# A change to a kernel

A Trainium2 kernel in raw Bass. Each change is traced through the code before it is run; then its result is given, and at the end why.

## The inputs

From the reference program:

~~~python
kernel_name = 'mk_vit_tower_cls_d1_tok_img4096_r4_efc593'
~~~

The reference program's inputs, by name, type and shape:

~~~text
x: float32 [64, 128, 64, 2]
cls_tok: float32 [1, 1, 1024]
L0_tok_log_dt: float32 [128]
L0_tok_B: float32 [128, 64, 2]
L0_tok_inv_A_real: float32 [128, 64]
L0_tok_A_imag: float32 [128, 64]
L0_attn_w_down: float32 [128, 1024]
L0_attn_b_down: float32 [128]
L0_attn_w_up: float32 [1024, 128]
L0_attn_b_up: float32 [1024]
L0_attn_gate1: float32 []
L0_attn_hy_in_w: float32 [552, 128]
L0_attn_hy_conv_w: float32 [288, 1, 7]
L0_attn_hy_conv_b: float32 [288]
L0_attn_hy_dt_bias: float32 [4]
L0_attn_hy_A_log: float32 [4]
L0_attn_hy_D: float32 [4]
L0_attn_hy_fcD_w: float32 [4, 256]
L0_attn_hy_norm_w: float32 [256]
L0_attn_hy_out_w: float32 [128, 256]
L0_ffn_base_W: float32 [1024, 1024]
L0_ffn_base_b: float32 [1024]
L0_ffn_router_W: float32 [15, 1024]
L0_ffn_router_b: float32 [15]
L0_ffn_A: float32 [8, 16, 1024]
L0_ffn_B: float32 [8, 1024, 16]
L0_ffn_expert_map: int32 [15]
~~~

## The kernel

This version passes the check below. Parts that the changes do not touch are left out, as marked.

~~~python
from contextlib import ExitStack
import numpy as np
import concourse.bass as bass
from concourse import mybir
F32 = mybir.dt.float32
F32R = mybir.dt.float32r
I32 = mybir.dt.int32
ALU = mybir.AluOpType
ACT = mybir.ActivationFunctionType
AX = mybir.AxisListType
P = 128
PI = float(np.pi)
# ... lines 13 to 20 left out
    def after(self, eng, n, j=None):
# ... lines 22 to 25 left out
def build(nc, x, cls_tok, log_dt, tok_B, inv_A_real, A_imag, w_down, b_down, w_up, b_up, gate1, in_w,
# ... lines 27 to 35 left out
    TAPS = conv_w.shape[2]
# ... lines 37 to 42 left out
    TILES = pairs + 1
    CLS = pairs
    with ExitStack() as keep:
# ... lines 46 to 62 left out
        earlier = sb("earlier", [P, P], F32R)
# ... lines 64 to 91 left out
        U = sb("U", [P, 2, 2, P])
        banks = [keep.enter_context(nc.psum_tensor(f"bank{i}", [P, 512], F32)) for i in range(8)]
        with ExitStack() as tmp:
# ... lines 95 to 224 left out
            def _(pool):
# ... lines 226 to 260 left out
                pool.memset(U[:, :, :, :], 0.0)
# ... lines 262 to 588 left out
        bX, bY, bZ = banks[5], banks[6], banks[7]
        FC0 = 4 * CS + 16
        NCONV, NDT, NSM = 2 * (TAPS - 1), 13, 8
        per = dict(cls_in=(1, 16), xswap=1, xt=1, xtc=1, wr=1, wi=2, wsum=1, v1=1, v2=1, vsum=1,
                   km=2, hev=4, st1=4, rs1=1, sd1=1, nm1=1, xh1=1, tt=1, tr1=2, xte=2, down=1, gelu=1,
                   pin=3, xms=1, conv0=4, conv=NCONV, cbm=TAPS - 1, cbc=TAPS - 1, dtc=NDT, asp=2, edt=1, xs=3, sz=1, trx=1, gram=1, xse=1,
                   rf=2, rb=2, seg=1, ex=1, g4=2, dd=1, nf=1, nb=1, ns=1, mm=1, xd=1, yy=1, y1=1, yz=1, sq=2,
                   ms=1, rs=1, yn=2, tyn=1, yte=1, outp=1, u2=1, gt=1, gth=1, gtl=1,
                   fetched=(2, 16), upb=(1, 16), baseb=(1, 16), up=2, h1=2, st2=4, rs2=1, nm2=1, xh2=1, tr2=2, xhi=2, xlo=2,
                   rt=1, sm=NSM, se=1, hw=1, trh=1, hwe=1, hwl=1, o=2, fin=2)
        S = {}
# ... lines 600 to 613 left out
        def inc(ins, name):
            ins.then_inc(S[name].sem, S[name].unit)
        def wait(eng, n, **at):
            for name, j in at.items():
                S[name].after(eng, n, j)
# ... lines 619 to 637 left out
        with nc.Block() as block:
            @block.sync
            def _(sp):
                def body(i, p):
# ... lines 642 to 651 left out
                    if active(i, 3, TILES):
# ... lines 653 to 656 left out
                        wait(sp, i - 4, gt=1)
# ... lines 658 to 660 left out
                    if active(i, 0, TILES):
# ... lines 662 to 664 left out
                        sp.dma_start(dst[:, HID:HID + P], U[:, p, 0, :]).then_inc(carry[p], 16)
# ... lines 666 to 694 left out
            def _(pool):
                def body(i, p):
                    A, A1, D, E = active(i, 0, CLS), active(i, 0, TILES), active(i, 4, TILES), active(i, 5, TILES)
                    H, G = active(i, 1, TILES + 2), active(i, 2, TILES + 2)
                    q, r, td, te = i - 1, i - 2, i - 4, i - 5
# ... lines 700 to 724 left out
                    def gram_back():
                        if G:
# ... lines 727 to 731 left out
                    def skip():
                        if G:
# ... lines 734 to 737 left out
                    def root_y():
                        if G:
# ... lines 740 to 758 left out
                    def bias_up():
                        if D:
                            wait(pool, td, fetched=2)
# ... lines 762 to 769 left out
                    def root_2():
                        if D:
                            wait(pool, td, st2=4)
                            wait(pool, td - 1, xh2=1)
# ... lines 774 to 809 left out
            def _(act):
                def copy(dst, src, name, scale=1.0):
                    inc(act.activation(dst, src, ACT.Copy, scale=scale), name)
                def body(i, p):
                    A, A1 = active(i, 0, CLS), active(i, 0, TILES)
                    D, E = active(i, 4, TILES), active(i, 5, TILES)
                    H, G = active(i, 1, TILES + 2), active(i, 2, TILES + 2)
                    q, r, td, te = i - 1, i - 2, i - 4, i - 5
                    def conv_first(c):
                        if H:
                            wait(act, q, pin=1 if c < 2 else 2)
                            wait(act, q - 1, trx=1, gram=1)
                            if c < 2:
                                src = bX[:, :].rearrange("p (c g t) -> p c g t", c=2, g=4)[:, c]
                                inc(act.activation(CX[:, c], src, ACT.Identity, bias=cb[:, c:c + 1],
                                                   scale=cw[:, c, TAPS - 1:TAPS]), "conv0")
                            else:
                                src = bY[0:BCP, 0:256].rearrange("p (g t) -> p g t", g=4)
                                inc(act.activation(CB[:, :, :], src, ACT.Identity, bias=cbb[:, 0:1],
                                                   scale=cwb[:, TAPS - 1:TAPS]), "conv0")
                    def keep_bc():
                        if H:
                            wait(act, q, pin=2)
                            wait(act, q - 1, cbm=TAPS - 1)
                            copy(CR[:, :, :], bY[0:BCP, 0:256].rearrange("p (g t) -> p g t", g=4), "conv0")
                    def scale_bc(s):
                        if H:
                            wait(act, q, conv0=4)
                            if s > 3:
                                wait(act, q, cbc=s - 3)
                            else:
                                wait(act, q - 1, cbc=TAPS - 1)
                            k = TAPS - 1 - s
                            copy(CM[:, s % 3, :, 0:CS], CR[:, :, :], "cbm", scale=cwb[:, k:k + 1])
                    def norm_y(a):
                        if G:
                            wait(act, r, rs=1)
                            ya = v3(XD[:, :, :].rearrange("p a b -> p (a b)"), 256)[:, a, :]
                            inc(act.activation(ya, ya, ACT.Copy, scale=RS[:, a:a + 1]), "yn")
                    def norm_1():
                        if A1:
                            wait(act, i, nm1=1, rs1=1)
                            wait(act, i - 1, tr1=2)
                            inc(act.activation(H0[:, :], T[:, p, :], ACT.Identity, bias=NM1[:, 0:1], scale=RS1[:, 0:1]), "xh1")
                    def norm_2():
                        if D:
                            wait(act, td, nm2=1, rs2=1, h1=2)
                            inc(act.activation(T2[:, :], HB[:, p, :], ACT.Identity, bias=NM2[:, 0:1], scale=RS2[:, 0:1]), "xh2")
                    def gated_hi():
                        if D:
                            wait(act, td, gt=1)
                            wait(act, td - 1, up=2)
                            copy(GTS[:, 0, :], GT[:, :], "gth")
                    def keep_x():
                        if A:
                            wait(act, i, xt=1)
                            wait(act, i - 1, wr=1, wi=2)
                            copy(XTC[:, :, :, :].rearrange("p a b c -> p (a b c)"), bK[:, 0:256], "xtc")
                    def keep_xs():
                        if G:
                            wait(act, r, trx=1)
                            wait(act, r - 1, xd=1)
                            copy(XS[:, :], bX[:, :], "xse")
                    def exp_decays():
                        if G:
                            wait(act, r, seg=1)
                            inc(act.activation(EX[:, :, :].rearrange("p a b -> p (a b)"), bZ[:, :], ACT.Exp), "ex")
                    def keep_h(b, h):
                        if A:
                            wait(act, i, km=b + 1)
                            wait(act, i - 2, xh1=1)
                            wait_carry(act, i - 2, p)
                            copy(T[CS * b:CS * (b + 1), p, HALF * h:HALF * (h + 1)], bK[CS * h:CS * (h + 1), :], "hev")
                    def exp_router():
                        if E:
                            wait(act, te, sm=2)
                            wait(act, te - 1, sm=NSM)
                            inc(act.activation(EL[:, :], LG[:, :], ACT.Exp, bias=NM[:, 0:1], accum_out=SE[:, 0:1]), "se")
                    def squares(a):
                        if G:
                            wait(act, r, yz=1)
                            wait(act, r - 1, ms=1)
                            if a:
                                wait(act, r, sq=1)
                            inc(act.activation(SQ[:, :], v3(XD[:, :, :].rearrange("p a b -> p (a b)"), 256)[:, a, :],
                                               ACT.Square, accum_out=SSQ[:, a:a + 1]), "sq")
                    def keep_y():
                        if G:
# ... lines 898 to 903 stand in the diff
                            wait(act, te - 1, o=2)
                            copy(HWS[:, 0, :], bR[:, 256:384], "hwe", scale=2.0)
                    def exp_dt():
                        if H:
                            wait(act, q, dtc=2)
                            inc(act.activation(SP16["u"][:, :, :, :], SP16["a"][:, :, :, :], ACT.Exp), "edt")
                    def silu_z():
                        if H:
                            wait(act, q, pin=3)
                            wait(act, r, yz=1)
                            inc(act.activation(SZ[:, :], bZ[:, :], ACT.Silu), "sz")
                    def keep_turned(g):
                        if A1:
                            wait(act, i, tr1=g + 1)
                            wait(act, i - 1, down=1)
                            copy(XHT[:, 4 * g:4 * g + 4, :], v3(bT[:, :], P), "xte")
                    def silu_x():
                        if H:
                            wait(act, q, conv=NCONV)
                            cx = CX[:, :, :, :].rearrange("p a b c -> p (a b c)")
                            inc(act.activation(cx, cx, ACT.Silu), "xs")
                    def silu_bc(k):
                        if H:
                            wait(act, q, cbc=TAPS - 1)
                            wait(act, r, gram=1)
                            n = slice(32 * k, 32 * k + DST)
                            inc(act.activation((BT, CT)[k][:, :], CB[n, :, :].rearrange("p b c -> p (b c)"), ACT.Silu), "xs")
                    def split_hi(g):
                        if D:
                            wait(act, td, tr2=g + 1)
                            wait(act, td - 2, o=2)
                            copy(XHI[:, p, 4 * g:4 * g + 4, :], v3(bT[:, :], P), "xhi")
                    def gelu():
                        if A1:
                            wait(act, i, down=1)
                            wait(act, i - 2, pin=3)
                            wait_carry(act, i - 2, p)
                            inc(act.activation(U[:, p, 0, :], bK[:, 0:P], ACT.Gelu, bias=bdn[:, 0:1]), "gelu")
                    keep_x()
                    keep_xs()
                    exp_decays()
                    keep_h(0, 0)
                    keep_h(0, 1)
                    squares(0)
                    squares(1)
                    conv_first(0)
                    conv_first(1)
                    norm_y(0)
                    norm_y(1)
                    keep_h(1, 0)
# ... lines 954 to 959 stand in the diff
                    scale_bc(1)
                    exp_dt()
                    scale_bc(2)
                    scale_bc(3)
                    norm_1()
                    scale_bc(4)
                    scale_bc(5)
                    scale_bc(6)
                    keep_turned(0)
                    silu_z()
                    keep_w()
                    norm_2()
                    keep_turned(1)
                    silu_x()
                    split_hi(0)
                    silu_bc(0)
                    silu_bc(1)
                    split_hi(1)
                    gelu()
                iterations(act, body)
            @block.vector
            def _(dve):
                TT, TS, STT = dve.tensor_tensor, dve.tensor_scalar, dve.scalar_tensor_tensor
                def body(i, p):
                    A, A1 = active(i, 0, CLS), active(i, 0, TILES)
                    D, E = active(i, 4, TILES), active(i, 5, TILES)
                    H, G = active(i, 1, TILES + 2), active(i, 2, TILES + 2)
                    q, r, td, te = i - 1, i - 2, i - 4, i - 5
                    xd = XD[:, :, :].rearrange("p a b -> p (a b)")
                    def conv(s, c):
                        if H:
                            if s == 1:
                                wait(dve, q, conv0=2)
                            else:
                                wait(dve, q, conv=2 * (s - 2) + c + 1)
                            src = bX[:, :].rearrange("p (c g t) -> p c g t", c=2, g=4)[:, c]
                            k = TAPS - 1 - s
                            inc(STT(CX[:, c, :, s:CS], src[:, :, 0:CS - s], cw[:, c, k:k + 1], CX[:, c, :, s:CS],
                                    ALU.mult, ALU.add), "conv")
                    def softplus(j):
                        if not H:
                            return
                        f = {n: t[:, :, :, :] for n, t in SP16.items()}
                        if j > 0:
                            wait(dve, q, dtc=j)
                        if j == 0:
                            wait(dve, q, conv0=4)
                            wait(dve, q - 1, nb=1)
                            ins = TT(f["x"], bY[:, 256:272].rearrange("p (a d h) -> p d a h", a=2, d=2),
                                     dtb[:, :].unsqueeze(1).unsqueeze(1).broadcast_to([P, 2, 2, NH]), ALU.add)
                        elif j == 1:
                            wait(dve, q - 1, edt=1)
                            ins = STT(f["a"], f["x"], -1.0, f["x"], ALU.mult, ALU.min)
                        elif j == 2:
                            wait(dve, q, edt=1)
                            ins = TS(f["z"], f["u"], 2.0, None, ALU.add)
                        elif j == 3:
                            ins = dve.reciprocal(f["w"], f["z"])
                        elif j == 4:
                            ins = TT(f["z"], f["u"], f["w"], ALU.mult)
                        elif j == 5:
                            ins = TT(f["w"], f["z"], f["z"], ALU.mult)
                        elif j == 6:
                            ins = TS(f["p"], f["w"], LOG1P[4], None, ALU.mult)
                        elif j < 10:
                            ins = STT(f["p"], f["p"], LOG1P[10 - j], f["w"], ALU.add, ALU.mult)
                        elif j == 10:
                            ins = STT(f["p"], f["p"], LOG1P[0], f["z"], ALU.add, ALU.mult)
                        elif j == 11:
                            wait(dve, q - 1, nb=1)
                            ins = STT(f["dt"], f["x"], 0.0, f["p"], ALU.max, ALU.add)
                        elif j == 12:
                            ins = TT(f["aa"], f["dt"],
                                     negA[:, :].unsqueeze(1).unsqueeze(1).broadcast_to([P, 2, 2, NH]), ALU.mult)
                        inc(ins, "dtc")
                    def kernel_p():
                        if A:
                            wait_x(dve, i, p)
                            wait(dve, i - 1, km=2)
                            inc(TT(VB[:, :, :, :], TB[:, p, :, TP].unsqueeze(2).broadcast_to([P, 2, 16, 16]),
                                   TB[:, p, :, TJR].unsqueeze(3).broadcast_to([P, 2, 16, 16]), ALU.mult), "v1")
                    def kernel_sum():
                        if A:
                            wait(dve, i, v2=1, v1=1)
                            inc(TT(VB[:, :, :, :], VB[:, :, :, :], V2[:, :, :, :], ALU.add), "vsum")
                    def shift_real():
                        if A:
                            wait(dve, i, xtc=1)
                            wait(dve, i - 1, km=2)
                            inc(TT(W[:, :, 1:4, :], XTC[:, 0, :, :].unsqueeze(2).broadcast_to([P, 2, 3, CS]),
                                   TB[:, p, :, TSR].unsqueeze(3).broadcast_to([P, 2, 3, CS]), ALU.mult), "wr")
                    def shift_sum():
                        if A:
                            wait(dve, i, wi=1, wr=1)
                            inc(TT(W[:, :, 1:4, :], W[:, :, 1:4, :], WI[:, :, :, :], ALU.add), "wsum")
                    def gram(d):
                        if G:
                            wait(dve, r, gram=1)
                            wait(dve, r - 1, nb=1, nf=1)
                            gr = bY[:, 0:2 * CS].rearrange("p (a c) -> p a c", a=2)
                            if d == 0:
                                ins = TT(GF[:, :, 1:CS], gr[:, :, 0:CS - 1],
                                         m_lt[:, 1:CS].unsqueeze(1).broadcast_to([P, 2, CS - 1]), ALU.mult)
                            else:
                                ins = TT(GB[:, :, 0:CS - 1], gr[:, :, 1:CS],
                                         m_gt[:, 0:CS - 1].unsqueeze(1).broadcast_to([P, 2, CS - 1]), ALU.mult)
                            inc(ins, "g4")
                    def skip_scale():
                        if G:
                            wait(dve, r, gram=1)
                            wait(dve, r - 1, xd=1)
                            inc(TT(DD[:, :].rearrange("p (a h) -> p a h", a=2), v3(bY[:, FC0:FC0 + 2 * NH], NH),
                                   Dbc[:, :].unsqueeze(1).broadcast_to([P, 2, NH]), ALU.add), "dd")
                    def gram_forth():
                        if G:
                            wait(dve, r, g4=2)
                            wait(dve, r - 1, outp=1, mm=1)
                            dtF = SP16["dt"][:, 0, :, :].unsqueeze(3).broadcast_to([P, 2, NH, CS])
                            inc(TT(NF[:, :, :].rearrange("p (a h) t -> p a h t", a=2),
                                   GF[:, :, :].unsqueeze(2).broadcast_to([P, 2, NH, CS]), dtF, ALU.mult), "nf")
                    def gram_sum():
                        if G:
                            wait(dve, r, nf=1, nb=1)
                            inc(TT(NF[:, :, :], NF[:, :, :], NB[:, :, :], ALU.add), "ns")
                    def mix_matrix():
                        if G:
                            wait(dve, r, ns=1, ex=1)
                            wait(dve, r - 1, yy=1)
                            inc(TT(Mt[:, :, :], NF[:, :, :], EX[:, :, :], ALU.mult), "mm")
                    def add_skip():
                        if G:
                            wait(dve, r, yy=1, xd=1)
                            inc(TT(xd, bX[:, :], xd, ALU.add), "y1")
                    def times_z():
                        if G:
                            wait(dve, r, y1=1, sz=1)
                            inc(TT(xd, xd, SZ[:, :], ALU.mult), "yz")
                    def mean_square():
                        if G:
                            wait(dve, r, sq=2)
                            wait(dve, r - 1, rs=1)
                            inc(TS(MS[:, :], SSQ[:, :], 1.0 / DIN, EPS, ALU.mult, ALU.add), "ms")
                    def gated_lo():
                        if D:
                            wait(dve, td, gth=1)
                            inc(TT(GTS[:, 1, :], GT[:, :], GTS[:, 0, :].bitcast(F32), ALU.subtract), "gtl")
                    def weighted_lo():
# ... lines 1107 to 1117 stand in the diff
                        if j:
                            wait(dve, te, sm=j)
                        if j == 0:
                            wait(dve, te, rt=1)
                            wait(dve, te - 1, se=1)
                            inc(TT(LG[:, :], bR[:, P:P + NR], rbias[:, :], ALU.add), "sm")
                        elif j == 1:
                            wait(dve, te - 1, se=1)
                            inc(dve.tensor_reduce(NM[:, :], LG[:, :], AX.X, ALU.max, negate=True), "sm")
                        elif j == 2:
                            wait(dve, te, se=1)
                            inc(dve.reciprocal(RE[:, :], SE[:, :]), "sm")
                        elif j == 3:
                            apart(dve)
                            inc(dve.max(P8[:, :], EL[:, :]), "sm")
                        elif j == 4:
                            apart(dve)
                            inc(dve.match_replace(PQ[:, :], P8[:, :], EL[:, :], 0.0), "sm")
                        elif j == 5:
                            inc(TT(PQ[:, :], EL[:, :], PQ[:, :], ALU.subtract), "sm")
                        elif j == 6:
                            inc(TT(PW[:, :, :], onehot[:, :, :], PQ[:, :].unsqueeze(1).broadcast_to([P, NE, NR]),
                                   ALU.mult), "sm")
                        elif j == 7:
                            inc(dve.tensor_reduce(WE[:, :], PW[:, :, :], AX.X, ALU.add), "sm")
                        elif j == 8:
                            wait(dve, te - 1, trh=1)
                            inc(STT(HW[:, :].rearrange("p (e r) -> p e r", e=NE), bR[:, 0:P].rearrange("p (e r) -> p e r", e=NE),
                                    RE[:, 0:1], WE[:, :].unsqueeze(2).broadcast_to([P, NE, RK]), ALU.mult, ALU.mult), "hw")
                    def stats_1(j):
                        if not A1:
                            return
                        if j < 2:
                            if isinstance(i, int) and i == CLS:
                                dve.wait_ge(S["cls_in"].sem, 16)
                            else:
                                wait(dve, i, hev=4)
                            inc(dve.bn_stats(ST1[:, j, :], T[:, p, HALF * j:HALF * (j + 1)]), "st1")
                        elif j == 2:
                            wait(dve, i, st1=2)
                            wait(dve, i - 1, nm1=1)
                            apart(dve)
                            inc(dve.bn_aggr(MV1[:, :], ST1[:, :, :].rearrange("p a b -> p (a b)")), "st1")
                        else:
                            wait(dve, i, st1=3)
                            inc(TS(VE1[:, :], MV1[:, 1:2], EPS, None, ALU.add), "st1")
                    def shift_1():
                        if A1:
                            wait(dve, i, rs1=1)
                            wait(dve, i - 1, xh1=1, tt=1)
                            inc(STT(NM1[:, :], MV1[:, 0:1], -1.0, RS1[:, 0:1], ALU.mult, ALU.mult), "nm1")
                    def gated_a():
                        if D:
                            wait(dve, td, fetched=2)
                            inc(TS(XM[:, :], XM[:, :], al1[:, 0:1], None, ALU.mult), "xms")
                    def gated_b():
                        if D:
                            wait(dve, td, xms=1)
                            wait(dve, r, outp=1)
                            wait(dve, td - 1, gth=1, gtl=1)
                            inc(STT(GT[:, :], bY[:, P:2 * P], be1[:, 0:1], XM[:, :], ALU.mult, ALU.add), "gt")
                    def residual(h):
                        if D:
                            wait(dve, td, up=h + 1, upb=1)
                            wait_stored(dve, td - 2, p)
                            c = slice(HALF * h, HALF * (h + 1))
                            inc(TT(HB[:, p, c], bT[:, :], T2[:, c], ALU.add), "h1")
                    def stats_2(j):
                        if not D:
                            return
                        if j < 2:
                            wait(dve, td, h1=j + 1)
                            inc(dve.bn_stats(ST2[:, j, :], HB[:, p, HALF * j:HALF * (j + 1)]), "st2")
                        elif j == 2:
                            wait(dve, td, st2=2)
                            apart(dve)
                            inc(dve.bn_aggr(MV2[:, :], ST2[:, :, :].rearrange("p a b -> p (a b)")), "st2")
                        else:
                            wait(dve, td, st2=3)
                            inc(TS(VE2[:, :], MV2[:, 1:2], EPS, None, ALU.add), "st2")
                    def shift_2():
                        if D:
                            wait(dve, td, rs2=1)
                            wait(dve, td - 1, xh2=1)
                            inc(STT(NM2[:, :], MV2[:, 0:1], -1.0, RS2[:, 0:1], ALU.mult, ALU.mult), "nm2")
                    def split_lo(g):
                        if D:
                            wait(dve, td, xhi=g + 1)
                            wait(dve, td - 2, o=2)
                            ks = slice(4 * g, 4 * g + 4)
                            inc(TT(XLO[:, p, ks, :], v3(bT[:, :], P), XHI[:, p, ks, :].bitcast(F32), ALU.subtract), "xlo")
                    def decays_forth(part):
                        if H:
                            wait(dve, q, asp=part + 1)
                            wait(dve, r, seg=1)
                            inc(TT(RF[:, part, :, :], m_lt[:, :].unsqueeze(1).broadcast_to([P, 2 * NH, CS]),
                                   decays(0, part), ALU.mult), "rf")
                    def split_decays(part):
                        if H:
                            if part == 0:
                                wait(dve, q, dtc=NDT)
                                wait(dve, r, rb=2, rf=2)
                                inc(dve.tensor_copy(AS[:, 0], SP16["aa"][:, :, :, :]), "asp")
                            else:
                                wait(dve, q, asp=1)
                                inc(TT(AS[:, 1], SP16["aa"][:, :, :, :], AS[:, 0].bitcast(F32), ALU.subtract), "asp")
                    def final(h):
                        if E:
                            wait(dve, te, o=h + 1, baseb=1)
                            c = slice(HALF * h, HALF * (h + 1))
                            inc(TT(HB[:, 1 - p, c], bO[h][:, :], HB[:, 1 - p, c], ALU.add), "fin")
                    kernel_p()
                    gram(0)
                    gram(1)
                    kernel_sum()
                    gram_forth()
                    gram_sum()
                    mix_matrix()
                    shift_real()
                    skip_scale()
                    shift_sum()
                    add_skip()
                    times_z()
                    mean_square()
                    conv(1, 0)
                    conv(1, 1)
                    conv(2, 0)
                    conv(2, 1)
                    conv(3, 0)
                    conv(3, 1)
                    stats_1(0)
                    gated_a()
# ... lines 1250 to 1256 stand in the diff
                    router(2)
                    gated_lo()
                    stats_1(3)
                    router(3)
                    conv(4, 1)
                    conv(5, 0)
                    router(4)
                    router(5)
                    softplus(0)
                    softplus(1)
                    residual(0)
                    router(6)
                    softplus(2)
                    shift_1()
                    softplus(3)
                    router(7)
                    stats_2(0)
                    residual(1)
                    softplus(4)
                    stats_2(1)
                    softplus(5)
                    softplus(6)
                    conv(5, 1)
                    stats_2(2)
                    softplus(7)
                    softplus(8)
                    router(8)
                    softplus(9)
                    softplus(10)
                    softplus(11)
                    stats_2(3)
                    conv(6, 0)
                    softplus(12)
                    shift_2()
                    conv(6, 1)
                    split_decays(0)
                    weighted_lo()
                    split_decays(1)
                    decays_forth(0)
                    decays_forth(1)
                    split_lo(0)
                    final(0)
                    final(1)
                    split_lo(1)
                iterations(dve, body)
            @block.tensor
            def _(pe):
                mm, tr = pe.matmul, pe.transpose
                def body(i, p):
                    A, A1 = active(i, 0, CLS), active(i, 0, TILES)
                    D, E = active(i, 4, TILES), active(i, 5, TILES)
                    H, G = active(i, 1, TILES + 2), active(i, 2, TILES + 2)
                    q, r, td, te = i - 1, i - 2, i - 4, i - 5
                    u = U[:, 1 - p, :, :].rearrange("p a t -> p (a t)")
                    def ffn(c0, c1, bank, ks, last=None):
                        for k in ks:
                            for n, (xs_, ws) in enumerate(((XHI, w_hi), (XHI, w_lo), (XLO, w_hi))):
                                ins = mm(bank[:, 0:c1 - c0], xs_[:, 1 - p, k, :], ws[:, k, c0:c1],
                                         start=(k == 0 and n == 0), stop=(last == k and n == 2))
                        return ins
                    def route(a, b):
                        if E:
                            if a == 0:
                                wait(pe, te, xlo=2)
                                wait(pe, te - 1, hwl=1)
                            ins = ffn(HID, FW, bR, range(a, b), last=KC - 1)
                            if b == KC:
                                inc(ins, "rt")
                    def bases(h, a, b):
                        if E:
                            if a == 0:
                                wait(pe, te, xlo=2)
                                wait(pe, te - 1, fin=h + 1)
                            ffn(HALF * h, HALF * (h + 1), bO[h], range(a, b))
                    def turn_h():
                        if E:
                            wait(pe, te, hw=1)
                            inc(tr(bR[:, 256:256 + P], HW[:, :], ident[:, :]), "trh")
                    def lora(h):
                        if E:
# ... lines 1337 to 1341 left out
                    def up(h):
                        if D:
                            if h == 0:
                                wait(pe, td, gtl=1)
                                bT_free(UP)
                            else:
                                wait(pe, td, h1=1)
# ... lines 1349 to 1352 left out
                    def turn_d(g):
                        if D:
                            if g == 0:
                                wait(pe, td, xh2=1)
                                bT_free(TURN_D)
                            else:
                                wait(pe, td, xlo=1)
# ... lines 1360 to 1372 left out
                    def bT_free(user):
                        if user == TURN_D:
                            wait(pe, min(i, CLS) if isinstance(i, int) else i, xte=2)
                            wait(pe, td, h1=2)
                        elif user == TURN_A:
                            if D:
                                wait(pe, td, h1=2)
                            wait(pe, td - 1, xlo=2)
                        else:
                            wait(pe, td - 1, xlo=2)
# ... lines 1383 to 1408 left out
                    def project_x():
                        if H:
# ... lines 1411 to 1414 left out
                            inc(ins, "pin")
                    def project_bc():
                        if H:
                            wait(pe, min(q, TILES - 1) if isinstance(i, int) else q, gelu=1)
                            wait(pe, r, u2=1)
                            wait(pe, td, gt=1)
                            for a in range(2):
                                mm(bY[:, 256 + 8 * a:264 + 8 * a], U[:, 1 - p, a, :], wbc[:, BCP:BCP + 2 * NH],
                                   start=True, stop=True)
                            inc(mm(bY[0:BCP, 0:256], wbc[:, 0:BCP], u, start=True, stop=True), "pin")
                    def project_z():
                        if H:
                            u_ready()
                            wait(pe, r, yte=1)
                            for a in range(2):
                                ins = mm(bZ[:, 256 * a:256 * (a + 1)], U[:, 1 - p, a, :], wz[:, :], start=True, stop=True)
                            inc(ins, "pin")
                    def u_ready():
                        wait(pe, min(q, TILES - 1) if isinstance(i, int) else q, gelu=1)
                        wait(pe, r - 1, u2=1)
                    def turn_xs():
                        if G:
# ... lines 1437 to 1442 left out
                    def grams():
                        if G:
                            wait(pe, r, dtc=1, xs=3, conv=NCONV)
                            for a in range(2):
                                for c in range(2):
                                    mm(bY[:, FC0 + NH * a:FC0 + NH * (a + 1)],
                                       CX[:, c, 2 * a:2 * a + 2, :].rearrange("p g t -> p (g t)"),
                                       fcT[:, c, :], start=(c == 0), stop=(c == 1))
                            for a in range(2):
                                for b in range(2):
                                    c = slice(P * a + CS * b, P * a + CS * (b + 1))
                                    ins = mm(bY[CS * b:CS * (b + 1), CS * a:CS * (a + 1)], BT[:, c], CT[:, c],
                                             start=True, stop=True)
                            inc(ins, "gram")
                    def decay_sums():
                        if G:
# ... lines 1459 to 1465 left out
                    def mix():
                        if G:
# ... lines 1468 to 1475 left out
                    def turn_y():
                        if G:
# ... lines 1478 to 1484 left out
                    def project_out():
                        if G:
                            wait(pe, r, yte=1, g4=2, dd=1)
                            yt = YT[:, :, :].rearrange("p a b -> p (a b)")
                            for c in range(2):
                                ins = mm(bY[:, 0:256], owT[:, c, :], yt[:, 256 * c:256 * (c + 1)], start=(c == 0), stop=(c == 1))
                            inc(ins, "outp")
# ... lines 1492 to 1561 left out
~~~

## The check

Each version is built for the chip and then run in the instruction-level simulator with its race detector on. The run must end, and the outputs must be finite and agree with the reference within bounds. A version can fail by a data race, a semaphore race, a deadlock, NaN or inf, wrong values, a read of memory that it has not written, or a refusal by the build. The simulator fills memory that was never written with NaN and refuses most reads of bytes that still belong to an earlier tile.

## Change 1, to the kernel above

~~~diff
--- before.py
+++ after.py
@@ -898,6 +898,11 @@
                             wait(act, r, tyn=1, mm=1)
                             wait(act, r - 1, outp=1)
                             copy(YT[:, :, :].rearrange("p a b -> p (a b)"), bZ[:, :], "yte")
+                    def layer_out():
+                        if G:
+                            wait(act, r, outp=1)
+                            wait(act, r - 1, pin=3)
+                            copy(U[:, p, 1, :], bY[:, 0:P], "u2")
                     def keep_w():
                         if E:
                             wait(act, te, trh=1)
@@ -954,6 +959,7 @@
                     keep_h(1, 1)
                     keep_y()
                     exp_router()
+                    layer_out()
                     gated_hi()
                     conv_first(2)
                     keep_bc()
@@ -1107,11 +1113,6 @@
                         if E:
                             wait(dve, te, hwe=1)
                             inc(STT(HWS[:, 1, :], bR[:, 256:384], 2.0, HWS[:, 0, :].bitcast(F32), ALU.mult, ALU.subtract), "hwl")
-                    def layer_out():
-                        if G:
-                            wait(dve, r, outp=1)
-                            wait(dve, r - 1, pin=3)
-                            inc(dve.tensor_copy(U[:, p, 1, :], bY[:, 0:P]), "u2")
                     def router(j):
                         if not E:
                             return
@@ -1250,7 +1251,6 @@
                     router(0)
                     stats_1(1)
                     router(1)
-                    layer_out()
                     gated_b()
                     stats_1(2)
                     conv(4, 0)
~~~

### Trace

1. Hunks in order.
   - Hunk 1 defines `layer_out` in the ACT body: waits `outp` of r and `pin=3` of r-1, reads `bY[:, 0:P]` (bank 6), writes `U[:, p, 1, :]`, increments `u2`.
   - Hunk 2 calls it on ACT between `exp_router()` and `gated_hi()`.
   - Hunk 3 deletes the DVE definition with the same waits, operands and semaphore.
   - Hunk 4 deletes the DVE call between `router(1)` and `gated_b()`.

2. Is the operand form legal? `copy(dst, src, name, scale=1.0)` issues `act.activation(..., ACT.Copy)`. ScalarE may read fp32 PSUM and write SBUF. `U` is `sb("U", [P, 2, 2, P])`, so one slice is [128,128], matching `bY[:, 0:P]`. `copy` increments through `inc`, the same unit. Values are unchanged by scale 1.0. Closed.

3. Does `u2` still have one producer? The DVE increment is gone and ACT adds one per active G. Readers printed: `project_bc` waits `u2` of r, `u_ready` waits `u2` of r-1. A single in-order queue produces the counts. Lines 600 to 613, which set the semaphores up, are left out.

4. Is the write to `U[:, p, 1, :]` ordered after its last readers? At i=4, p=0, the slot was last read at i=3, where `U[:, 1 - p, ...]` is slot 0 for q=2. The printed wait names r-1=1, one tile older than q=2. However, ACT ran `silu_z` at i=3 with `wait(act, q, pin=3)` for q=2, and `project_z` follows its sisters through in-order PE, provided it is issued last, as the third `pin`. The write is behind those reads.

5. Can the new place deadlock? ACT `layer_out` waits `outp` of r, which needs `yte` (ACT `keep_y`, earlier in the same body), `g4` and `dd` (DVE `gram`, `skip_scale`, early). `conv_first(2)` waits `pin=2`, whose `project_bc` waits `u2` of r and `gt` of td; `layer_out` stands before `conv_first(2)` on ACT, and `gated_b` stands on DVE before `softplus(0)`. `exp_router` needs `sm=2` from DVE `router(1)`, before `gated_b`. No cycle appears in the printed lines.

6. What did the removed DVE place order? On DVE the next instruction was `gated_b`, `STT(GT[:, :], bY[:, P:2 * P], ...)`, also a reader of bank 6. Both were on one in-order queue. Now one is on ACT, one on DVE. Does any wait order them?
   - `gated_b` waits `xms` of td, `outp` of r, `gth` and `gtl` of td-1. None is `u2` of r; at i=4, td-1 is -1, and on later trips `gth` of td-1 came from the previous body.
   - `layer_out` waits `outp` of r and `pin=3` of r-1, not `gt`.
   - After it, `gated_hi` waits `gt`, which orders `gated_hi` behind `gated_b` but not `layer_out`.
   
   At i=4 (r=2, td=0, both G and D active) one `outp` increment releases both readers. The middle trips repeat it.

7. Do two reads matter, on disjoint columns 0:128 and 128:256? `[P, 512]` F32 is 2 KiB, one bank, and both cover all 128 partitions. The Trainium skill's page on PSUM states that any two different engines on one bank and quadrant collide, ScalarE-read with VectorE-read included, and with disjoint columns too. The hardware does not arbitrate.

8. Does the kernel's design treat it that way? `softplus(0)` reads `bY[:, 256:272]` on DVE behind `conv0=4`, although the data needs only the projection; that wait keeps it behind ACT's reads of bY. `conv(1, 0)` waits `conv0=2` although its own columns need only the first. These waits separate readers of one bank, and the moved read has none.

9. Remaining place: PE's rewrite of bY in `project_bc` waits both `u2` of r and `gt` of td, so PE stays behind both readers. That closes the PE side only.

10. Weighing: values, counts and progress hold up. The one fault is the unordered ACT read `bY[:, 0:P]` against the DVE read `bY[:, P:2 * P]`, released by the same `outp`, from i=4 on. The forecast is a PSUM bank conflict reported as a data race; the remaining doubt is whether the detector counts two reads.

Verdict before the run: it fails with a data race (chance of passing: 14 in 100).

### Result

The version failed with a data race.

~~~text
PsumBankConflict: PSUM bank conflict (core 0): Activation READ(bank6) and the earlier DVE READ(bank6) both use PSUM bank 6, partitions 0-31, and nothing orders them: the earlier instruction is DVE instruction #325 and engine Activation is only synchronized with DVE instructions through #315.
Prior Instruction I-4676 : DVE TensorScalarPtr wait:S[outp]>=3 out=[dt.float32@GT_set:[[128, 128], [1, 128]]] in=[dt.float32@bank6_set+128:[[512, 128], [1, 128]], dt.float32@be1_set:[[1, 128], [1, 1]], dt.float32@XM_set:[[128, 128], [1, 128]]] op0=AluOpType.mult reverse0=False op1=AluOpType.add reverse1=False apply_transpose=False is_tensor_scalar_addr=False is_scalar_tensor_tensor=True is_tensor_tensor_scan=False negate_second_output=False  update:S[gt]++1
Current Instruction I-2785 : ACT Activation wait:S[pin]>=6 out=[dt.float32@U_set+128:[[512, 128], [1, 128]]] in=[dt.float32@bank6_set:[[512, 128], [1, 128]], 0, 1, 0] func=ActivationFunctionType.Copy  update:S[u2]++1
~~~

## Trying a fix

Step 6 found this fault. DVE instruction #325, waiting `outp` >= 3, is `gated_b`; the Activation instruction, waiting `pin` >= 6, is `layer_out`. ACT knows DVE only through #315, and both read bank 6. The repair puts `gated_b` behind `u2` of r.

~~~diff
--- before.py
+++ after.py
@@ -1175,5 +1175,5 @@
                         if D:
                             wait(dve, td, xms=1)
-                            wait(dve, r, outp=1)
+                            wait(dve, r, outp=1, u2=1)
                             wait(dve, td - 1, gth=1, gtl=1)
                             inc(STT(GT[:, :], bY[:, P:2 * P], be1[:, 0:1], XM[:, :], ALU.mult, ALU.add), "gt")
~~~

`gated_b` now starts after ACT's copy has finished. `g4` and `dd` precede `outp`, `softplus(0)` waits `conv0=4`, and `conv_first(2)` follows `gt` through `pin=2`, so the other printed DVE readers are apart from ACT's. The new risk is a cycle, but `layer_out` needs only `outp` and earlier ACT work, whose `sm=2` comes from `router(1)`, ahead of `gated_b`. A fault resting on left-out lines remains possible. Chance of passing: 91 in 100.

The patched version passed the check.

The run confirms that the added `u2=1` ends the conflict without a deadlock; the patched version was not run on a chip. It cures the fault and keeps the copy on ACT. It gives up `gated_b` starting before ACT's copy ends; a wait for `gt` in `layer_out`, with D active, would be another place. The forecast's "`layer_out` needs only `outp` and earlier ACT work" is false: it also waits `pin=3` of r-1.

## Why change 1 failed

The deciding rule is on the Trainium skill's page on PSUM: two engines on one bank and quadrant collide, reads against reads and disjoint columns included. When the reads overlap in time, a chip raises `PSUM_COLLISION` and mostly returns wrong data (not run). In the passing kernel both reads stood on the DVE queue, one engine, so they could not be such a pair.

The trace in hindsight. The forecast was right, and by the reported cause. Step 6 decided it and holds, and step 7 supplied the rule. Step 4 leaned on unprinted PE order, saying so with "provided it is issued last"; step 3 left the semaphore setup to unprinted lines. The result settles the doubt in step 10: the checker does count two reads of one bank. The failing run does not by itself settle the deadlock question of step 5, but the patched version, with one more wait, ran to the end.

To carry over. When a PSUM read moves to another engine, list every access the old engine still makes to that bank and quadrant, reads and other columns included, and find a semaphore that now orders each pair the old queue kept apart.
